# Storage of the transposed gated LoRA activations during the pair stage of a fused AdaLN + clustered FFN kernel

A Trainium2 kernel in raw Bass, reviewed for correctness before it was run.

## The reference

~~~python
import numpy as np
import jax
import jax.numpy as jnp
def _softmax(x, axis=-1):
    return jax.nn.softmax(x, axis=axis)
def _gelu(x):
    return jax.nn.gelu(x, approximate=True)
def _silu(x):
    return jax.nn.silu(x)
def _sigmoid(x):
    return jax.nn.sigmoid(x)
def _layernorm(x, axis=-1, eps=1e-05):
    m = jnp.mean(x, axis=axis, keepdims=True)
    v = jnp.var(x, axis=axis, keepdims=True)
    return (x - m) / jnp.sqrt(v + eps)
def _scatter_add(tgt, idx, src, axis=0):
    return tgt.at[idx].add(src)
def _segment_sum(src, seg, n):
    return jax.ops.segment_sum(src, seg, n)
kernel_name = 'mk_adaln_ffn_d1_seqx_r4_1817b6'
def setup_inputs(seed: int=0):
    np.random.seed(seed)
    _w = jnp.asarray
    def _rec_inputs():
        import jax
        import jax.numpy as jnp
        _rk = jax.random.key(seed)
        x = -0.000125 + 0.9999 * jax.random.normal(jax.random.fold_in(_rk, 1), (8, 256, 1024), jnp.float32)
        _lenS = 256 - jax.random.randint(jax.random.fold_in(_rk, 7), (8,), 0, max(1, 256 // 4) + 1, jnp.int32)
        _lenS2 = 256 - jax.random.randint(jax.random.fold_in(_rk, 8), (8,), 0, max(1, 256 // 4) + 1, jnp.int32)
        itok_B_0_7 = jax.random.randint(jax.random.fold_in(_rk, 11), (8,), 0, 8, jnp.int32)
        return (x, itok_B_0_7)
    x, itok_B_0_7 = _rec_inputs()
    def _L0_cond_setup():
        import jax, jax.numpy as jnp
        import numpy as np
        TOP_K = 2
        LANG_BIAS = 5.0
        SCALING = 32.0 / 16.0
        LANGUAGE_PAD_ID = -1
        key = jax.random.key(seed)
        ks = jax.random.split(key, 6)
        B, T, D, O, E, R = (4, 512, 1024, 1024, 8, 16)
        x = jax.random.normal(ks[0], (B, T, D), dtype=jnp.float32)
        language_ids = jax.random.randint(ks[1], (B,), 0, E).astype(jnp.int64)
        W = jax.random.normal(ks[2], (O, D), dtype=jnp.float32) * (1.0 / np.sqrt(D))
        Wr = jax.random.normal(ks[3], (E, D), dtype=jnp.float32) * (1.0 / np.sqrt(D))
        A = jax.random.normal(ks[4], (E, R, D), dtype=jnp.float32) * (1.0 / np.sqrt(D))
        Bm = jax.random.normal(ks[5], (O, R), dtype=jnp.float32) * 0.0
        Bm = jnp.broadcast_to(Bm, (E, O, R)) + jax.random.normal(ks[5], (E, O, R), dtype=jnp.float32) * 0.02
        return {'x': x, 'language_ids': language_ids, 'W': W, 'Wr': Wr, 'A': A, 'B': Bm}
    _L0_cond_all = _L0_cond_setup()
    _L0_cond_in = {k: v for k, v in _L0_cond_all.items() if k in ('W', 'Wr', 'A', 'B')}
    del _L0_cond_all
    def _L0_ffn_setup():
        import jax, jax.numpy as jnp
        import numpy as np
        IN_F = 1024
        OUT_F = 1024
        N_CLUSTERS = 64
        THRESHOLD = 0.01
        TEMPERATURE = 0.1
        BATCH, SEQ = (4, 512)
        key = jax.random.key(seed)
        k1, k2, k3, k4, k5 = jax.random.split(key, 5)
        s = 1.0 / np.sqrt(IN_F)
        return {'input': jax.random.normal(k1, (BATCH, SEQ, IN_F), dtype=jnp.float32), 'weight': jax.random.normal(k2, (OUT_F, IN_F), dtype=jnp.float32) * s, 'bias': jax.random.uniform(k3, (OUT_F,), dtype=jnp.float32, minval=-s, maxval=s), 'centroids': jax.random.normal(k4, (N_CLUSTERS, IN_F), dtype=jnp.float32) * s, 'assignments': jax.random.randint(k5, (OUT_F,), 0, N_CLUSTERS, dtype=jnp.int32)}
    _L0_ffn_all = _L0_ffn_setup()
    _L0_ffn_in = {k: v for k, v in _L0_ffn_all.items() if k in ('weight', 'bias', 'centroids', 'assignments')}
    del _L0_ffn_all
    return {'x': x, 'itok_B_0_7': itok_B_0_7, 'L0_cond_W': _L0_cond_in['W'], 'L0_cond_Wr': _L0_cond_in['Wr'], 'L0_cond_A': _L0_cond_in['A'], 'L0_cond_B': _L0_cond_in['B'], 'L0_ffn_weight': _L0_ffn_in['weight'], 'L0_ffn_bias': _L0_ffn_in['bias'], 'L0_ffn_centroids': _L0_ffn_in['centroids'], 'L0_ffn_assignments': _L0_ffn_in['assignments']}
def reference(x, itok_B_0_7, L0_cond_W, L0_cond_Wr, L0_cond_A, L0_cond_B, L0_ffn_weight, L0_ffn_bias, L0_ffn_centroids, L0_ffn_assignments):
    import jax
    import jax.numpy as jnp
    def _L0_cond_ref(x, language_ids, W, Wr, A, B):
        import jax, jax.numpy as jnp
        import numpy as np
        TOP_K = 2
        LANG_BIAS = 5.0
        SCALING = 32.0 / 16.0
        LANGUAGE_PAD_ID = -1
        base = jnp.einsum('btd,od->bto', x, W)
        E = Wr.shape[0]
        logits = jnp.einsum('btd,ed->bte', x.astype(jnp.float32), Wr.astype(jnp.float32))
        expert_targets = language_ids
        valid = expert_targets >= 0
        tgt = jnp.where(valid, expert_targets, 0)
        bias = jax.nn.one_hot(tgt, E, dtype=logits.dtype) * LANG_BIAS
        bias = jnp.where(valid[:, None], bias, 0.0)
        logits = logits + bias[:, None, :]
        topw, topi = jax.lax.top_k(logits, TOP_K)
        weights = jax.nn.softmax(topw, axis=-1)
        gates = jnp.sum(jax.nn.one_hot(topi, E, dtype=weights.dtype) * weights[..., None], axis=-2)
        gates = gates.astype(x.dtype)
        h = jnp.einsum('btd,erd->bter', x, A)
        lora_out = jnp.einsum('bter,bte,eor->bto', h, gates, B)
        return base + SCALING * lora_out
    def _L0_ffn_ref(input, weight, bias, centroids, assignments):
        import jax, jax.numpy as jnp
        import numpy as np
        IN_F = 1024
        OUT_F = 1024
        N_CLUSTERS = 64
        THRESHOLD = 0.01
        TEMPERATURE = 0.1
        BATCH, SEQ = (4, 512)
        shape = input.shape
        x = input.reshape(-1, shape[-1])
        dots = jax.nn.softmax(x @ centroids.T / TEMPERATURE, axis=-1)
        hits = dots > THRESHOLD
        query_sel = jnp.any(hits, axis=1)
        cluster_sel = jnp.any(hits, axis=0)
        row_sel = cluster_sel[assignments]
        dense = x @ weight.T + bias
        out = jnp.where(query_sel[:, None] & row_sel[None, :], dense, jnp.zeros((), dense.dtype))
        return out.reshape(*shape[:-1], -1)
    x = x + _L0_ffn_ref(_L0_cond_ref(x, itok_B_0_7, L0_cond_W, L0_cond_Wr, L0_cond_A, L0_cond_B), L0_ffn_weight, L0_ffn_bias, L0_ffn_centroids, L0_ffn_assignments)
    return x
_drawn_inputs = setup_inputs
def setup_inputs(seed=0):
    import zlib
    import numpy as np
    out = dict(_drawn_inputs(seed))
    spreads = {}
    factors = {'L0_cond_Wr': 4.992, 'L0_ffn_bias': 4.394}
    for name, (base, spread) in spreads.items():
        noise = np.random.default_rng([zlib.crc32(name.encode()), seed]).standard_normal(out[name].shape)
        drawn = base * np.exp(spread * noise) if base else spread * noise
        out[name] = jnp.asarray(drawn.astype(out[name].dtype))
    for name, factor in factors.items():
        out[name] = (out[name] * factor).astype(out[name].dtype)
    return out
~~~

## The kernel before

This version failed with a data race:

~~~text
PsumBankConflict: PSUM bank conflict (core 0): DVE READ(ps_out) and the earlier Activation READ(ps_out) both use PSUM bank 6, partitions 0-31, and nothing orders them: the earlier instruction is Activation instruction #48 and engine DVE is only synchronized with Activation instructions through #47. Two engines may not access one 2048-byte PSUM bank within the same 32-partition quadrant at the same time, reads included and whether or not their bytes overlap (here partitions 0-127 on Activation and 0-127 on DVE): the bank is one single-ported RAM per partition and the hardware does not arbitrate. On trn2 the NEFF runs to completion and NRT reports TRAINIUM_NC_ERROR_TYPE_PSUM_COLLISION (NRT_EXEC_COMPLETED_WITH_ERR, code 1004), a colliding read can return corrupted data and a colliding Activation or DVE write is mostly dropped; measured for every pairing of a PE write, an Activation read or write and a DVE read or write in one block, clean across quadrants and across banks. Order the two with a semaphore wait, or put them on different banks. (neuron-cc's scheduler fences such pairs, in a pass concourse does not run; Tile serializes the accesses to each PSUM bank.)
Prior Instruction I-446 : ACT Activation out=[dt.float32@hgt_all_set:R[Activation_tmp_444][[2048, 128], [1, 256]]] in=[dt.float32@ps_out_set+1024:[[2048, 128], [1, 256]], 0, 1, 0] func=ActivationFunctionType.Copy  update:S[hgt_stored]++1
[cut]
~~~

~~~python
from contextlib import ExitStack
import concourse.bass as bass
from concourse import mybir
ALU = mybir.AluOpType
ACT = mybir.ActivationFunctionType
AX_X = mybir.AxisListType.X
F32 = mybir.dt.float32
F32R = mybir.dt.float32r
BF16 = mybir.dt.bfloat16
I32 = mybir.dt.int32
U32 = mybir.dt.uint32
P = 128
HALF = 512
LANG_BIAS = 5.0
SCALING = 2.0
THRESHOLD = 0.01
TEMPERATURE = 0.1
def adaln_ffn_kernel(nc, x, ids, W, Wr, A, B, V, bias, cent, assign, out):
    NB, S, D = x.shape
    O = W.shape[0]
    E, R, _ = A.shape
    C = cent.shape[0]
    FO = V.shape[0]
    ER = E * R
    T = NB * S
    NT = T // P
    NPAIR = NT // 2
    KD = D // P
    KO = O // P
    NV = FO // P
    AW = ER + E
    AWG = AW + C
    PAIRS_PER_LOOP = 2
    NLOOP = NPAIR // PAIRS_PER_LOOP
    TURN_V = 1
    TURN_PAIR = TURN_V + NV
    TURN_MAIN = TURN_PAIR + NT
    assert S == 2 * P and ER == P and KD == KO == NV == NPAIR == 8 and FO == 2 * HALF and C <= P
    x_t = x.rearrange("b s d -> (b s) d")
    out_t = out.rearrange("b s d -> (b s) d")
    W_t = W.rearrange("(p j) d -> p j d", j=KO)
    B_t = B.rearrange("e (p j) r -> p e (j r)", j=KO)
    def b_view(raw):
        return raw[:].rearrange("p (e a) b -> p e (a b)", e=E)
    def b_raw_view(raw):
        return raw[:].rearrange("p e (j r) -> p j e r", r=R)
    def b_split_view(split):
        return split[:].rearrange("p j (e r) -> p j e r", r=R)
    with ExitStack() as ctx:
        def sb(name, shape, dt, stack=ctx):
            return stack.enter_context(nc.sbuf_tensor(name, shape, dt))
        def sem(name):
            return ctx.enter_context(nc.semaphore(name))
        ident = sb("ident", [P, P], F32)
        aw_hi = sb("aw_hi", [P, KD, AWG], F32R)
        aw_lo = sb("aw_lo", [P, KD, AWG], F32R)
        gb_hi = sb("gb_hi", [P, C], F32R)
        gb_lo = sb("gb_lo", [P, C], F32R)
        xraw = [sb(f"xraw{b}", [P, D], F32) for b in range(2)]
        xt_hi = [sb("xt0_hi", [P, KD, P], F32R), None]
        xt_lo = [sb("xt0_lo", [P, KD, P], F32R), None]
        hgt_all = sb("hgt_all", [P, T], F32)
        onehot_a = sb("onehot_a", [C, FO], BF16)
        iota8 = sb("iota8", [P, E], F32)
        pidx = sb("pidx", [P, 1], F32)
        lang_bias = sb("lang_bias", [P, NB, E], F32)
        ones_b = sb("ones_b", [P, P], BF16)
        hit_sum = sb("hit_sum", [P, 2, C], F32)
        hit_b = sb("hit_b", [P, 2, C], BF16)
        csel = sb("csel", [C, P], BF16)
        qsel = sb("qsel", [P, NT], F32)
        rl = sb("rl", [P, 2, E], F32)
        m8 = sb("m8", [P, 2, 8], F32)
        idx8 = sb("idx8", [P, 2, 8], U32)
        diff = sb("diff", [P, 2], F32)
        e2 = sb("e2", [P, 2], F32)
        den = sb("den", [P, 2], F32)
        wts = sb("wts", [P, 2, 2], F32)
        pick = sb("pick", [P, 2, 2, E], F32)
        gates = sb("gates", [P, 2, E], F32)
        hg = sb("hg", [P, 2, ER], F32)
        mx = sb("mx", [P, 2], F32)
        negb = sb("negb", [P, 2], F32)
        ex = sb("ex", [P, 2, C], F32)
        esum = sb("esum", [P, 2], F32)
        rsum = sb("rsum", [P, 2], F32)
        hits = sb("hits", [P, 2, C], F32)
        with ExitStack() as early:
            a_raw = sb("a_raw", [ER, D], F32, early)
            wr_raw = sb("wr_raw", [E, D], F32, early)
            cent_raw = sb("cent_raw", [C, O], F32, early)
            vraw = [sb(f"vraw{b}", [P, O], F32, early) for b in range(2)]
            ids_raw = sb("ids_raw", [P, NB], I32, early)
            as_raw = sb("as_raw", [C, FO], I32, early)
            as_neg = sb("as_neg", [C, FO], F32, early)
            as_wrap = sb("as_wrap", [C, FO], F32, early)
            as_idx = sb("as_idx", [C, FO], F32, early)
        g_hi = sb("g_hi", [P, KD + 1, FO], F32R)
        g_lo = sb("g_lo", [P, KD + 1, FO], F32R)
        with ExitStack() as middle:
            vt_hi = sb("vt_hi", [P, KO, FO], F32R, middle)
            vt_lo = sb("vt_lo", [P, KO, FO], F32R, middle)
            wraw = [sb(f"wraw{b}", [P, KO, P], F32, middle) for b in range(2)]
            w_hi = [sb(f"w{b}_hi", [P, KO, P], F32R, middle) for b in range(2)]
            w_lo = [sb(f"w{b}_lo", [P, KO, P], F32R, middle) for b in range(2)]
            with ExitStack() as first:
                ct_hi = sb("ct_hi", [P, KO, C], F32R, first)
                ct_lo = sb("ct_lo", [P, KO, C], F32R, first)
            hgt_hi = sb("hgt_hi", [P, 2 * P], F32R, middle)
            hgt_lo = sb("hgt_lo", [P, 2 * P], F32R, middle)
        xt_hi[1] = sb("xt1_hi", [P, KD, P], F32R)
        xt_lo[1] = sb("xt1_lo", [P, KD, P], F32R)
        hx_hi = [sb(f"hx{b}_hi", [P, P], F32R) for b in range(2)]
        hx_lo = [sb(f"hx{b}_lo", [P, P], F32R) for b in range(2)]
        bias_row = sb("bias_row", [P, FO], F32)
        mask_row = sb("mask_row", [P, FO], F32)
        dense = sb("dense", [P, FO], F32)
        masked = [sb(f"masked{b}", [P, FO], F32) for b in range(2)]
        result = [sb(f"result{b}", [P, FO], F32) for b in range(2)]
        ps_turn = ctx.enter_context(nc.psum_tensor("ps_turn", [P, 2, HALF], F32))
        ps_aw = ctx.enter_context(nc.psum_tensor("ps_aw", [P, 2, HALF], F32))
        ps_out = ctx.enter_context(nc.psum_tensor("ps_out", [P, 2, FO], F32))
        ps_g = ps_out[:, 0, :]
        ps_hgt = ps_out[:, 1, 0:2 * P]
        small_landed = sem("small_landed")
        assign_landed = sem("assign_landed")
        bias_landed = sem("bias_landed")
        w_landed = [sem(f"w_landed{b}") for b in range(2)]
        v_landed = [sem(f"v_landed{b}") for b in range(2)]
        x_landed = [sem(f"x_landed{b}") for b in range(2)]
        out_stored = [sem(f"out_stored{b}") for b in range(2)]
        const_ready = sem("const_ready")
        setup_step = sem("setup_step")
        small_turned = sem("small_turned")
        small_hi = sem("small_hi")
        small_lo = sem("small_lo")
        turned = [sem(f"turned{h}") for h in range(2)]
        turn_hi = [sem(f"turn_hi{h}") for h in range(2)]
        turn_lo = [sem(f"turn_lo{h}") for h in range(2)]
        w_hi_done = [sem(f"w_hi_done{b}") for b in range(2)]
        w_lo_done = [sem(f"w_lo_done{b}") for b in range(2)]
        gc_ready = [sem(f"gc_ready{b}") for b in range(2)]
        gc_hi = [sem(f"gc_hi{b}") for b in range(2)]
        gc_lo = [sem(f"gc_lo{b}") for b in range(2)]
        g_ready = [sem(f"g_ready{c}") for c in range(2)]
        g_hi_done = [sem(f"g_hi_done{c}") for c in range(2)]
        g_lo_done = [sem(f"g_lo_done{c}") for c in range(2)]
        aw_ready = [sem(f"aw_ready{c}") for c in range(2)]
        router = sem("router")
        e2_ready = sem("e2_ready")
        gates_ready = sem("gates_ready")
        hg_ready = sem("hg_ready")
        hgt_ready = sem("hgt_ready")
        hgt_stored = sem("hgt_stored")
        hgt_hi_done = sem("hgt_hi_done")
        hgt_lo_done = sem("hgt_lo_done")
        logits_ready = sem("logits_ready")
        soft = sem("soft")
        exp_done = sem("exp_done")
        hit_ready = sem("hit_ready")
        count_ready = sem("count_ready")
        csel_ready = sem("csel_ready")
        mask_ready = sem("mask_ready")
        mask_done = sem("mask_done")
        hx_hi_done = sem("hx_hi_done")
        hx_lo_done = sem("hx_lo_done")
        main_ready = [sem(f"main_ready{b}") for b in range(2)]
        added = [sem(f"added{b}") for b in range(2)]
        masked_done = [sem(f"masked_done{b}") for b in range(2)]
        result_done = [sem(f"result_done{b}") for b in range(2)]
        ROUTER_STEPS = 13
        SOFT_STEPS = 7
        block = ctx.enter_context(nc.Block())
        @block.sync
        def _(sp):
            sp.dma_start(a_raw[:], A.rearrange("e r d -> (e r) d")).then_inc(small_landed, 16)
            sp.dma_start(wr_raw[:], Wr).then_inc(small_landed, 16)
            sp.dma_start(cent_raw[:], cent).then_inc(small_landed, 16)
            def load_w(buf, visit, d):
                sp.wait_ge(w_hi_done[buf], visit)
                sp.wait_ge(w_lo_done[buf], visit)
                sp.dma_start(wraw[buf][:], W_t[:, :, bass.ts(d, P)]).then_inc(w_landed[buf], 16)
            def load_b(buf, visit):
                sp.wait_ge(w_hi_done[buf], visit)
                sp.wait_ge(w_lo_done[buf], visit)
                sp.dma_start(b_view(wraw[buf]), B_t).then_inc(w_landed[buf], 16)
            def load_v(buf, block):
                sp.dma_start(vraw[buf][:], V[bass.ts(block, P), :]).then_inc(v_landed[buf], 16)
            def load_x(buf, tile):
                sp.dma_start(xraw[buf][:], x_t[bass.ts(tile, P), :]).then_inc(x_landed[buf], 16)
            for s in range(2):
                load_w(s, 0, s)
                load_v(s, s)
            sp.dma_start(ids_raw[:], ids.partition_broadcast(P)).then_inc(assign_landed, 16)
            sp.dma_start(as_raw[:], assign.partition_broadcast(C)).then_inc(assign_landed, 16)
            with sp.Fori(1, NLOOP) as i:
                for s in range(2):
                    load_w(s, i, 2 * i + s)
                    sp.wait_ge(turned[1], TURN_V + 2 * i + s - 1)
                    load_v(s, 2 * i + s)
            load_b(0, NLOOP)
            load_w(1, NLOOP, 0)
            load_x(0, 0)
            load_x(1, 1)
            def stage2(i, s, last):
                if last:
                    load_b(1, NLOOP + 4)
                else:
                    load_w(s, NLOOP + 1 + i, 2 * i + s + 1)
                for c in range(2):
                    sp.wait_ge(turned[1], TURN_PAIR + 4 * i + 2 * s + 1 + c)
                    load_x(c, c if last else 4 * i + 2 * s + 2 + c)
            with sp.Fori(0, NLOOP - 1) as i:
                for s in range(2):
                    stage2(i, s, False)
            stage2(NLOOP - 1, 0, False)
            stage2(NLOOP - 1, 1, True)
            sp.wait_ge(g_ready[1], KD + 1)
            sp.dma_start(bias_row[:], bias.partition_broadcast(P)).then_inc(bias_landed, 16)
            def stage3(i, b, last):
                sp.wait_ge(result_done[b], i + 1)
                sp.dma_start(out_t[bass.ts(2 * i + b, P), :], result[b][:]).then_inc(out_stored[b], 16)
                if not last:
                    sp.wait_ge(turned[1], TURN_MAIN + 2 * i + b + 1)
                    load_x(b, 2 * i + 2 + b)
            with sp.Fori(0, NPAIR - 1) as i:
                for b in range(2):
                    stage3(i, b, False)
            for b in range(2):
                stage3(NPAIR - 1, b, True)
            for b in range(2):
                sp.wait_ge(out_stored[b], 16 * NPAIR)
        @block.gpsimd
        def _(pool):
            nc.gpsimd.memset(ident[:], 0.0).then_inc(const_ready, 1)
            pool.wait_ge(const_ready, 1)
            nc.gpsimd.affine_select(out=ident[:], in_=ident[:], compare_op=ALU.not_equal, fill=1.0, base=0,
                                    pattern=[[-1, P]], channel_multiplier=1).then_inc(const_ready, 1)
            nc.gpsimd.iota(iota8[:], [[1, E]], base=0, channel_multiplier=0,
                           allow_small_or_imprecise_dtypes=True).then_inc(const_ready, 1)
            nc.gpsimd.iota(pidx[:], [[0, 1]], base=0, channel_multiplier=1,
                           allow_small_or_imprecise_dtypes=True).then_inc(const_ready, 1)
            nc.gpsimd.memset(ones_b[:], 1.0).then_inc(const_ready, 1)
            with pool.Fori(0, NPAIR) as i:
                for b in range(2):
                    pool.wait_ge(masked_done[b], i + 1)
                    pool.wait_ge(x_landed[b], 16 * (NPAIR + 1 + i))
                    pool.wait_ge(out_stored[b], 16 * i)
                    nc.gpsimd.tensor_tensor(result[b][:], masked[b][:], xraw[b][:],
                                            ALU.add).then_inc(result_done[b], 1)
        @block.scalar
        def _(act):
            def copy(dst, src):
                return nc.scalar.activation(dst, src, ACT.Copy)
            def turn_to(dst_of_half, turn):
                for h in range(2):
                    act.wait_ge(turned[h], turn + 1)
                    copy(dst_of_half(h), ps_turn[:, h, :].rearrange("p (k t) -> p k t", t=P)).then_inc(turn_hi[h], 1)
            def split_w(buf, visit, is_b=False):
                act.wait_ge(w_landed[buf], 16 * (visit + 1))
                if is_b:
                    copy(b_split_view(w_hi[buf]), b_raw_view(wraw[buf])).then_inc(w_hi_done[buf], 1)
                else:
                    copy(w_hi[buf][:], wraw[buf][:]).then_inc(w_hi_done[buf], 1)
            def xt_half(b):
                return lambda h: xt_hi[b][:, 4 * h:4 * h + 4, :]
            turn_to(lambda h: aw_hi[:, 4 * h:4 * h + 4, 0:ER], 0)
            act.wait_ge(small_turned, 2)
            copy(aw_hi[:, :, ER:AW], ps_aw[:, 0, 0:KD * E].rearrange("p (k e) -> p k e", e=E)).then_inc(small_hi, 1)
            copy(ct_hi[:], ps_aw[:, 1, 0:KO * C].rearrange("p (k c) -> p k c", c=C)).then_inc(small_hi, 1)
            def centroid_block(s, visit, dst):
                act.wait_ge(gc_ready[s], visit + 1)
                copy(dst, ps_aw[:, s, 0:C]).then_inc(gc_hi[s], 1)
            with act.Fori(0, NLOOP) as i:
                for s in range(2):
                    act.wait_ge(gc_ready[s], i)
                    split_w(s, i)
                    centroid_block(s, i, aw_hi[:, bass.ds(2 * i + s, 1), AW:AWG].rearrange("p a c -> p (a c)"))
                    turn_to(lambda h: vt_hi[:, 4 * h:4 * h + 4, bass.ts(2 * i + s, P)], TURN_V + 2 * i + s)
            act.wait_ge(gc_ready[0], NLOOP)
            split_w(0, NLOOP, is_b=True)
            centroid_block(0, NLOOP, gb_hi[:])
            act.wait_ge(gc_ready[1], NLOOP)
            split_w(1, NLOOP)
            def g_half(c, m):
                act.wait_ge(g_ready[c], m + 1)
                copy(g_hi[:, bass.ds(m, 1), c * HALF:(c + 1) * HALF].rearrange("p a f -> p (a f)"),
                     ps_g[:, c * HALF:(c + 1) * HALF]).then_inc(g_hi_done[c], 1)
            def stage2(i, s, last):
                n = 2 * i + s
                act.wait_ge(aw_ready[1], n)
                turn_to(xt_half(0), TURN_PAIR + 2 * n)
                act.wait_ge(gc_ready[0], NLOOP + 1)
                act.wait_ge(g_ready[1], n)
                split_w(s, NLOOP + 1 + i, is_b=last)
                act.wait_ge(aw_ready[0], n + 1)
                turn_to(xt_half(0), TURN_PAIR + 2 * n + 1)
                g_half(0, n)
                act.wait_ge(router, ROUTER_STEPS * n + 7)
                nc.scalar.activation(e2[:], diff[:], ACT.Exp).then_inc(e2_ready, 1)
                act.wait_ge(hgt_ready, n + 1)
                copy(hgt_hi[:], ps_hgt).then_inc(hgt_hi_done, 1)
                copy(hgt_all[:, bass.ts(n, 2 * P)], ps_hgt).then_inc(hgt_stored, 1)
                g_half(1, n)
                act.wait_ge(logits_ready, n + 1)
                act.wait_ge(soft, SOFT_STEPS * n + 2)
                for c in range(2):
                    nc.scalar.activation(ex[:, c, :], ps_aw[:, c, AW:AWG], ACT.Exp, bias=negb[:, c:c + 1],
                                         scale=1.0 / TEMPERATURE, accum_out=esum[:, c:c + 1]).then_inc(exp_done, 1)
            with act.Fori(0, NLOOP - 1) as i:
                for s in range(2):
                    stage2(i, s, False)
            stage2(NLOOP - 1, 0, False)
            stage2(NLOOP - 1, 1, True)
            def split_hg(b, tile):
                copy(hx_hi[b][:], hgt_all[:, bass.ts(tile, P)]).then_inc(hx_hi_done, 1)
            act.wait_ge(aw_ready[1], NPAIR)
            turn_to(xt_half(0), TURN_MAIN)
            g_half(0, KD)
            g_half(1, KD)
            act.wait_ge(hgt_stored, NPAIR)
            split_hg(0, 0)
            act.wait_ge(mask_ready, 1)
            copy(mask_row[:].rearrange("p (c f) -> p c f", c=2), ps_aw[:]).then_inc(mask_done, 1)
            with act.Fori(0, NPAIR - 1) as i:
                act.wait_ge(main_ready[1], i)
                turn_to(xt_half(1), TURN_MAIN + 2 * i + 1)
                split_hg(1, 2 * i + 1)
                act.wait_ge(main_ready[0], i + 1)
                turn_to(xt_half(0), TURN_MAIN + 2 * i + 2)
                split_hg(0, 2 * i + 2)
            act.wait_ge(main_ready[1], NPAIR - 1)
            turn_to(xt_half(1), TURN_MAIN + NT - 1)
            split_hg(1, NT - 1)
        @block.vector
        def _(dve):
            def rest(dst, src, hi):
                return nc.vector.tensor_tensor(dst, src, hi.bitcast(F32), ALU.subtract)
            def turn_to(hi_of_half, lo_of_half, turn):
                for h in range(2):
                    dve.wait_ge(turn_hi[h], turn + 1)
                    rest(lo_of_half(h), ps_turn[:, h, :].rearrange("p (k t) -> p k t", t=P),
                         hi_of_half(h)).then_inc(turn_lo[h], 1)
            def split_w(buf, visit, is_b=False):
                dve.wait_ge(w_hi_done[buf], visit + 1)
                if is_b:
                    rest(b_split_view(w_lo[buf]), b_raw_view(wraw[buf]),
                         b_split_view(w_hi[buf])).then_inc(w_lo_done[buf], 1)
                else:
                    rest(w_lo[buf][:], wraw[buf][:], w_hi[buf][:]).then_inc(w_lo_done[buf], 1)
            def turn_x(b, turn):
                turn_to(lambda h: xt_hi[b][:, 4 * h:4 * h + 4, :], lambda h: xt_lo[b][:, 4 * h:4 * h + 4, :], turn)
            turn_to(lambda h: aw_hi[:, 4 * h:4 * h + 4, 0:ER], lambda h: aw_lo[:, 4 * h:4 * h + 4, 0:ER], 0)
            dve.wait_ge(small_hi, 1)
            rest(aw_lo[:, :, ER:AW], ps_aw[:, 0, 0:KD * E].rearrange("p (k e) -> p k e", e=E),
                 aw_hi[:, :, ER:AW]).then_inc(small_lo, 1)
            dve.wait_ge(small_hi, 2)
            rest(ct_lo[:], ps_aw[:, 1, 0:KO * C].rearrange("p (k c) -> p k c", c=C),
                 ct_hi[:]).then_inc(small_lo, 1)
            def centroid_block(s, visit, hi, lo):
                dve.wait_ge(gc_hi[s], visit + 1)
                rest(lo, ps_aw[:, s, 0:C], hi).then_inc(gc_lo[s], 1)
            with dve.Fori(0, NLOOP) as i:
                for s in range(2):
                    split_w(s, i)
                    centroid_block(s, i, aw_hi[:, bass.ds(2 * i + s, 1), AW:AWG].rearrange("p a c -> p (a c)"),
                                   aw_lo[:, bass.ds(2 * i + s, 1), AW:AWG].rearrange("p a c -> p (a c)"))
                    turn_to(lambda h: vt_hi[:, 4 * h:4 * h + 4, bass.ts(2 * i + s, P)],
                            lambda h: vt_lo[:, 4 * h:4 * h + 4, bass.ts(2 * i + s, P)], TURN_V + 2 * i + s)
            split_w(0, NLOOP, is_b=True)
            centroid_block(0, NLOOP, gb_hi[:], gb_lo[:])
            dve.wait_ge(const_ready, 5)
            dve.wait_ge(assign_landed, 32)
            nc.vector.memset(hit_sum[:], 0.0).then_inc(setup_step, 1)
            nc.vector.tensor_tensor(lang_bias[:], ids_raw[:].unsqueeze(2).broadcast_to([P, NB, E]),
                                    iota8[:].unsqueeze(1).broadcast_to([P, NB, E]),
                                    ALU.is_equal).then_inc(setup_step, 1)
            nc.vector.tensor_scalar(as_neg[:], as_raw[:], 0.0, float(C), ALU.is_lt, ALU.mult).then_inc(setup_step, 1)
            dve.wait_ge(setup_step, 3)
            nc.vector.tensor_scalar(lang_bias[:], lang_bias[:], LANG_BIAS, None, ALU.mult).then_inc(setup_step, 1)
            nc.vector.tensor_tensor(as_wrap[:], as_raw[:], as_neg[:], ALU.add).then_inc(setup_step, 1)
            dve.wait_ge(setup_step, 5)
            nc.vector.tensor_scalar(as_idx[:], as_wrap[:], 0.0, float(C - 1), ALU.max, ALU.min).then_inc(setup_step, 1)
            dve.wait_ge(setup_step, 6)
            nc.vector.tensor_scalar(onehot_a[:], as_idx[:], pidx[0:C, :], None, ALU.is_equal).then_inc(setup_step, 1)
            dve.wait_ge(setup_step, 7)
            split_w(1, NLOOP)
            def g_half(c, m):
                dve.wait_ge(g_hi_done[c], m + 1)
                at = (slice(None), bass.ds(m, 1), slice(c * HALF, (c + 1) * HALF))
                rest(g_lo[at].rearrange("p a f -> p (a f)"), ps_g[:, c * HALF:(c + 1) * HALF],
                     g_hi[at].rearrange("p a f -> p (a f)")).then_inc(g_lo_done[c], 1)
            def route(n):
                base = ROUTER_STEPS * n
                dve.wait_ge(aw_ready[1], n + 1)
                def biased(c):
                    nc.vector.tensor_tensor(rl[:, c, :], ps_aw[:, c, ER:AW],
                                            lang_bias[:, bass.ds(n, 1), :].rearrange("p a e -> p (a e)"),
                                            ALU.add).then_inc(router, 1)
                def gap(c):
                    nc.vector.tensor_tensor(diff[:, c:c + 1], m8[:, c, 1:2], m8[:, c, 0:1],
                                            ALU.subtract).then_inc(router, 1)
                biased(0)
                dve.wait_ge(router, base + 1)
                biased(1)
                nc.vector.max(m8[:, 0, :], rl[:, 0, :]).then_inc(router, 1)
                dve.wait_ge(router, base + 3)
                gap(0)
                nc.vector.max(m8[:, 1, :], rl[:, 1, :]).then_inc(router, 1)
                nc.vector.max_index(idx8[:, 0, :], m8[:, 0, :], rl[:, 0, :]).then_inc(router, 1)
                dve.wait_ge(router, base + 5)
                gap(1)
                nc.vector.max_index(idx8[:, 1, :], m8[:, 1, :], rl[:, 1, :]).then_inc(router, 1)
                dve.wait_ge(router, base + 8)
                nc.vector.tensor_tensor(pick[:], iota8[:].unsqueeze(1).unsqueeze(1).broadcast_to([P, 2, 2, E]),
                                        idx8[:, :, 0:2].unsqueeze(3).broadcast_to([P, 2, 2, E]),
                                        ALU.is_equal).then_inc(router, 1)
                dve.wait_ge(e2_ready, n + 1)
                nc.vector.tensor_scalar(den[:], e2[:], 1.0, 1.0 / SCALING, ALU.add, ALU.mult).then_inc(router, 1)
                dve.wait_ge(router, base + 10)
                nc.vector.reciprocal(wts[:, :, 0], den[:]).then_inc(router, 1)
                dve.wait_ge(router, base + 11)
                nc.vector.tensor_tensor(wts[:, :, 1], wts[:, :, 0], e2[:], ALU.mult).then_inc(router, 1)
                dve.wait_ge(router, base + 12)
                nc.vector.tensor_tensor(pick[:], pick[:], wts[:].unsqueeze(3).broadcast_to([P, 2, 2, E]),
                                        ALU.mult).then_inc(router, 1)
                dve.wait_ge(router, base + 13)
                nc.vector.tensor_tensor(gates[:], pick[:, :, 0, :], pick[:, :, 1, :],
                                        ALU.add).then_inc(gates_ready, 1)
                dve.wait_ge(gates_ready, n + 1)
                nc.vector.tensor_tensor(hg[:].rearrange("p c (e r) -> p c e r", r=R),
                                        ps_aw[:, :, 0:ER].rearrange("p c (e r) -> p c e r", r=R),
                                        gates[:].unsqueeze(3).broadcast_to([P, 2, E, R]),
                                        ALU.mult).then_inc(hg_ready, 1)
            def softmax_hits(n):
                base = SOFT_STEPS * n
                dve.wait_ge(logits_ready, n + 1)
                nc.vector.tensor_reduce(mx[:], ps_aw[:, :, AW:AWG], AX_X, ALU.max).then_inc(soft, 1)
                dve.wait_ge(soft, base + 1)
                nc.vector.tensor_scalar(negb[:], mx[:], -1.0 / TEMPERATURE, None, ALU.mult).then_inc(soft, 1)
                dve.wait_ge(exp_done, 2 * n + 2)
                nc.vector.reciprocal(rsum[:], esum[:]).then_inc(soft, 1)
                dve.wait_ge(soft, base + 3)
                for c in range(2):
                    nc.vector.tensor_scalar(hits[:, c, :], ex[:, c, :], rsum[:, c:c + 1], THRESHOLD,
                                            ALU.mult, ALU.is_gt).then_inc(soft, 1)
                dve.wait_ge(soft, base + 5)
                nc.vector.tensor_reduce(qsel[:, bass.ts(n, 2)], hits[:], AX_X, ALU.max).then_inc(soft, 1)
                nc.vector.tensor_tensor(hit_sum[:], hit_sum[:], hits[:], ALU.add).then_inc(soft, 1)
            def stage2(i, s, last):
                n = 2 * i + s
                turn_x(0, TURN_PAIR + 2 * n)
                split_w(s, NLOOP + 1 + i, is_b=last)
                turn_x(0, TURN_PAIR + 2 * n + 1)
                g_half(0, n)
                route(n)
                dve.wait_ge(hgt_hi_done, n + 1)
                rest(hgt_lo[:], ps_hgt, hgt_hi[:]).then_inc(hgt_lo_done, 1)
                g_half(1, n)
                softmax_hits(n)
            with dve.Fori(0, NLOOP - 1) as i:
                for s in range(2):
                    stage2(i, s, False)
            stage2(NLOOP - 1, 0, False)
            stage2(NLOOP - 1, 1, True)
            dve.wait_ge(soft, SOFT_STEPS * NPAIR)
            nc.vector.tensor_copy(hit_b[:], hit_sum[:]).then_inc(hit_ready, 1)
            def split_hg(b, tile):
                dve.wait_ge(hx_hi_done, tile + 1)
                rest(hx_lo[b][:], hgt_all[:, bass.ts(tile, P)], hx_hi[b][:]).then_inc(hx_lo_done, 1)
            def finish(b, i):
                tile = 2 * i + b
                dve.wait_ge(main_ready[b], i + 1)
                nc.vector.tensor_tensor(dense[:], ps_out[:, b, :], bias_row[:], ALU.add).then_inc(added[b], 1)
                dve.wait_ge(added[b], i + 1)
                dve.wait_ge(result_done[b], i)
                nc.vector.scalar_tensor_tensor(out=masked[b][:], in0=dense[:], scalar=qsel[:, bass.ds(tile, 1)],
                                               in1=mask_row[:], op0=ALU.mult, op1=ALU.mult).then_inc(masked_done[b], 1)
            turn_x(0, TURN_MAIN)
            g_half(0, KD)
            dve.wait_ge(count_ready, 1)
            nc.vector.tensor_scalar(csel[:], ps_aw[0:C, 0, 0:P], 0.0, None, ALU.is_gt).then_inc(csel_ready, 1)
            g_half(1, KD)
            split_hg(0, 0)
            dve.wait_ge(mask_done, 1)
            dve.wait_ge(bias_landed, 16)
            with dve.Fori(0, NPAIR - 1) as i:
                turn_x(1, TURN_MAIN + 2 * i + 1)
                split_hg(1, 2 * i + 1)
                finish(0, i)
                turn_x(0, TURN_MAIN + 2 * i + 2)
                split_hg(0, 2 * i + 2)
                finish(1, i)
            turn_x(1, TURN_MAIN + NT - 1)
            split_hg(1, NT - 1)
            for b in range(2):
                finish(b, NPAIR - 1)
        @block.tensor
        def _(pe):
            def turn(src_of_k, number):
                for h in range(2):
                    if not (isinstance(number, int) and number == 0):
                        pe.wait_ge(turn_lo[h], number)
                    for k in range(4):
                        last = nc.tensor.transpose(ps_turn[:, h, k * P:(k + 1) * P], src_of_k(4 * h + k), ident[:])
                    last.then_inc(turned[h], 1)
            def product(dst, left, right, j0=0, j1=KO, of=KO):
                for j in range(j0, j1):
                    l_hi, l_lo = left(j)
                    r_hi, r_lo = right(j)
                    nc.tensor.matmul(dst, l_hi, r_hi, start=(j == 0), stop=False)
                    nc.tensor.matmul(dst, l_hi, r_lo, start=False, stop=False)
                    last = nc.tensor.matmul(dst, l_lo, r_hi, start=False, stop=(j == of - 1))
                return last
            pe.wait_ge(const_ready, 2)
            pe.wait_ge(small_landed, 48)
            turn(lambda k: a_raw[:, k * P:(k + 1) * P], 0)
            for k in range(KD):
                last = nc.tensor.transpose(ps_aw[:, 0, k * E:(k + 1) * E], wr_raw[:, k * P:(k + 1) * P],
                                           ident[0:E, 0:E])
            last.then_inc(small_turned, 1)
            for j in range(KO):
                last = nc.tensor.transpose(ps_aw[:, 1, j * C:(j + 1) * C], cent_raw[:, j::KO], ident[0:C, 0:C])
            last.then_inc(small_turned, 1)
            def w_block(buf):
                return lambda j: (w_hi[buf][:, j, :], w_lo[buf][:, j, :])
            def centroid_block(buf, visit):
                pe.wait_ge(w_lo_done[buf], visit + 1)
                pe.wait_ge(gc_lo[buf], visit)
                last = product(ps_aw[:, buf, 0:C], w_block(buf), lambda j: (ct_hi[:, j, :], ct_lo[:, j, :]))
                last.then_inc(gc_ready[buf], 1)
            pe.wait_ge(small_lo, 2)
            with pe.Fori(0, NLOOP) as i:
                for s in range(2):
                    centroid_block(s, i)
                    pe.wait_ge(v_landed[s], 16 * (i + 1))
                    turn(lambda k: vraw[s][:, k::KO], TURN_V + 2 * i + s)
            centroid_block(0, NLOOP)
            def g_part(buf, c, j0, j1):
                return product(ps_g[:, c * HALF:(c + 1) * HALF], w_block(buf),
                               lambda j: (vt_hi[:, j, c * HALF:(c + 1) * HALF], vt_lo[:, j, c * HALF:(c + 1) * HALF]),
                               j0, j1)
            def token_product(c, number):
                for h in range(2):
                    pe.wait_ge(turn_lo[h], number + 1)
                last = product(ps_aw[:, c, 0:AWG], lambda k: (xt_hi[0][:, k, :], xt_lo[0][:, k, :]),
                               lambda k: (aw_hi[:, k, :], aw_lo[:, k, :]))
                last.then_inc(aw_ready[c], 1)
            def turn_tile(b, visit, number):
                pe.wait_ge(x_landed[b], 16 * (visit + 1))
                turn(lambda k: xraw[b][:, k * P:(k + 1) * P], number)
            for h in range(2):
                pe.wait_ge(turn_lo[h], TURN_PAIR)
                pe.wait_ge(gc_lo[h], NLOOP + 1 - h)
            def stage2(i, s):
                n = 2 * i + s
                buf = 1 - s
                turn_tile(0, n, TURN_PAIR + 2 * n)
                pe.wait_ge(w_lo_done[buf], NLOOP + 1 + i if buf else NLOOP + 2 + i)
                pe.wait_ge(g_lo_done[0], n)
                g_part(buf, 0, 0, 6)
                pe.wait_ge(exp_done, 2 * n)
                token_product(0, TURN_PAIR + 2 * n)
                turn_tile(1, n, TURN_PAIR + 2 * n + 1)
                g_part(buf, 0, 6, KO).then_inc(g_ready[0], 1)
                pe.wait_ge(g_lo_done[1], n)
                g_part(buf, 1, 0, 2)
                token_product(1, TURN_PAIR + 2 * n + 1)
                g_part(buf, 1, 2, 7)
                pe.wait_ge(hg_ready, n + 1)
                pe.wait_ge(hgt_lo_done, n)
                pe.wait_ge(hgt_stored, n)
                for c in range(2):
                    last = nc.tensor.transpose(ps_hgt[:, c * P:(c + 1) * P], hg[:, c, :], ident[:])
                last.then_inc(hgt_ready, 1)
                g_part(buf, 1, 7, KO).then_inc(g_ready[1], 1)
                pe.wait_ge(hgt_lo_done, n + 1)
                for c in range(2):
                    for hl, gb in ((hgt_hi, gb_hi), (hgt_hi, gb_lo), (hgt_lo, gb_hi)):
                        last = nc.tensor.matmul(ps_aw[:, c, AW:AWG], hl[:, c * P:(c + 1) * P], gb[:],
                                                start=False, stop=True, skip_group_check=True)
                last.then_inc(logits_ready, 1)
            with pe.Fori(0, NLOOP) as i:
                for s in range(2):
                    stage2(i, s)
            turn_tile(0, NPAIR, TURN_MAIN)
            pe.wait_ge(w_lo_done[1], NLOOP + 5)
            pe.wait_ge(g_lo_done[0], KD)
            g_part(1, 0, 0, KO).then_inc(g_ready[0], 1)
            pe.wait_ge(hit_ready, 1)
            pe.wait_ge(exp_done, NT)
            for c in range(2):
                last = nc.tensor.matmul(ps_aw[0:C, 0, 0:P], hit_b[:, c, :], ones_b[:], start=(c == 0), stop=(c == 1))
            last.then_inc(count_ready, 1)
            pe.wait_ge(g_lo_done[1], KD)
            g_part(1, 1, 0, KO).then_inc(g_ready[1], 1)
            pe.wait_ge(csel_ready, 1)
            for c in range(2):
                last = nc.tensor.matmul(ps_aw[:, c, :], csel[:], onehot_a[:, c * HALF:(c + 1) * HALF],
                                        start=True, stop=True)
            last.then_inc(mask_ready, 1)
            def main_tile(b, i, tile, turn_next):
                for h in range(2):
                    pe.wait_ge(turn_lo[h], TURN_MAIN + tile + 1)
                pe.wait_ge(hx_lo_done, tile + 1)
                pe.wait_ge(added[b], i)
                for k in range(KD + 1):
                    l_hi = xt_hi[b][:, k, :] if k < KD else hx_hi[b][:]
                    l_lo = xt_lo[b][:, k, :] if k < KD else hx_lo[b][:]
                    first, final = k == 0, k == KD
                    for g in (g_hi, g_lo):
                        for c in range(2):
                            nc.tensor.matmul(ps_out[:, b, c * HALF:(c + 1) * HALF], l_hi,
                                             g[:, k, c * HALF:(c + 1) * HALF], start=first and g is g_hi, stop=False)
                    for c in range(2):
                        last = nc.tensor.matmul(ps_out[:, b, c * HALF:(c + 1) * HALF], l_lo,
                                                g_hi[:, k, c * HALF:(c + 1) * HALF], start=False, stop=final)
                    if k == 5 and turn_next:
                        turn_tile(1 - b, NPAIR + i + b, TURN_MAIN + tile + 1)
                last.then_inc(main_ready[b], 1)
            for c in range(2):
                pe.wait_ge(g_lo_done[c], KD + 1)
            pe.wait_ge(hgt_stored, NPAIR)
            with pe.Fori(0, NPAIR - 1) as i:
                for b in range(2):
                    main_tile(b, i, 2 * i + b, True)
            main_tile(0, NPAIR - 1, NT - 2, True)
            main_tile(1, NPAIR - 1, NT - 1, False)
_INS = ["x", "itok_B_0_7", "L0_cond_W", "L0_cond_Wr", "L0_cond_A", "L0_cond_B",
        "L0_ffn_weight", "L0_ffn_bias", "L0_ffn_centroids", "L0_ffn_assignments"]
def kernel(**inputs):
    import numpy as np
    import concourse.bacc as bacc
    from concourse.bass_utils import run_bass_kernel_spmd
    nc = bacc.Bacc("TRN2", target_bir_lowering=False, num_devices=1)
    arrays, args = {}, []
    for name in _INS:
        a = np.ascontiguousarray(inputs[name])
        arrays[f"in_{name}"] = a
        args.append(nc.dram_tensor(f"in_{name}", a.shape, mybir.dt.from_np(a.dtype), kind="ExternalInput").ap())
    shape = inputs["x"].shape
    out = nc.dram_tensor("out_0", shape, F32, kind="ExternalOutput").ap()
    adaln_ffn_kernel(nc, *args, out)
    r = run_bass_kernel_spmd(nc, [arrays], core_ids=[0])
    return r.results[0]["out_0"]
~~~

## The change

The kernel folds the conditioning weights and the FFN weight into one matrix `g`, computes router, LoRA and centroid logits per pair of token tiles, then runs a main pass over all tiles with masks and residual. For each pair, the gated LoRA activations are transposed into `ps_hgt` and split into `hgt_hi` and `hgt_lo`, and a full fp32 copy is kept in `hgt_all` for the main pass. This version makes that copy on the Vector engine, directly after it computes `hgt_lo` from the same PSUM bytes. The Scalar engine then reads the bank once, and its existing `hgt_hi_done` signal orders the two engines.

~~~diff
--- before.py
+++ after.py
@@ -299,9 +299,8 @@
                 act.wait_ge(router, ROUTER_STEPS * n + 7)
                 nc.scalar.activation(e2[:], diff[:], ACT.Exp).then_inc(e2_ready, 1)
                 act.wait_ge(hgt_ready, n + 1)
                 copy(hgt_hi[:], ps_hgt).then_inc(hgt_hi_done, 1)
-                copy(hgt_all[:, bass.ts(n, 2 * P)], ps_hgt).then_inc(hgt_stored, 1)
                 g_half(1, n)
                 act.wait_ge(logits_ready, n + 1)
                 act.wait_ge(soft, SOFT_STEPS * n + 2)
                 for c in range(2):
@@ -455,8 +454,9 @@
                 g_half(0, n)
                 route(n)
                 dve.wait_ge(hgt_hi_done, n + 1)
                 rest(hgt_lo[:], ps_hgt, hgt_hi[:]).then_inc(hgt_lo_done, 1)
+                nc.vector.tensor_copy(hgt_all[:, bass.ts(n, 2 * P)], ps_hgt).then_inc(hgt_stored, 1)
                 g_half(1, n)
                 softmax_hits(n)
             with dve.Fori(0, NLOOP - 1) as i:
                 for s in range(2):
~~~

## The check

The check is the build for the chip, then a run in the instruction-level simulator with its race detector on. The run must end, and the outputs must be finite and agree with the reference within bounds. The ways it can end:

A. it passes
B. a data race: two accesses to the same memory (SBUF, PSUM or DRAM) that nothing orders, a PSUM bank conflict among them
C. a semaphore race: a wait that different increments can meet, or an increment or clear that is not ordered with a wait and can change what the wait sees
D. deadlock or hang: instructions wait on each other for ever, whether the build finds the cycle, the simulator stops, or the run times out
E. NaN or inf turns up in an output or on the way
F. wrong values: finite, but they differ from the reference by more than the check allows
G. a read of memory that was never written or still holds another tile's data, or an access out of bounds
H. the build refuses the kernel: no space, an operand or instruction that the hardware rules do not allow, or a check of the builder such as low-precision accumulation
I. the chip stops the program with an error

## The review, before the run

**The bank that conflicted.** `ps_hgt = ps_out[:, 1, 0:2 * P]` lies in PSUM bank 6.
- PE writes it by transposes, then `hgt_ready`.
- ACT reads it once, in `copy(hgt_hi[:], ps_hgt)`, which increments `hgt_hi_done`.
- DVE waits `hgt_hi_done, n + 1`, then runs `rest(hgt_lo...)` and the new `tensor_copy`.

No ACT access to the bank remains after the signal, so the reported pair is gone. The PSUM page of the Trainium skill counts two reads by different engines on one bank and quadrant as a collision. The two remaining DVE reads share one engine.

**Reuse of bank 6.** At pair n PE waits `hgt_lo_done, n` and `hgt_stored, n` before the next transposes. `hgt_stored` now rises once per pair on DVE, after the copy, and reaches 8. The main pass waits `hgt_stored, NPAIR` before `main_tile(1, ...)` writes banks 6 and 7.

**`hgt_all`.** DVE writes columns 256n to 256n+255. ACT waits `hgt_stored, NPAIR` before `split_hg(0, 0)`. DVE's later reads follow `hx_hi_done`, so DVE to ACT to DVE is closed. The copy is fp32 to fp32 with equal shapes, and DVE may read PSUM.

**Deadlock.** The copy adds no wait. DVE reaches it before any PE or ACT wait on that count can block DVE.

**Paths the earlier run stopped short of:**
- `hgt_hi`: ACT rewrites it after `logits_ready` of the previous pair and `hgt_ready`, itself behind `hgt_lo_done, n`. `hgt_lo` is rewritten after `logits_ready` too.
- Logits: columns 136..199 of banks 2 and 3 were written by `token_product`, so the `start=False` matmuls accumulate. PE first waits `hgt_lo_done, n + 1`, which follows the gated multiply's reads.
- `ps_aw`: the max follows `logits_ready`, exp follows `soft` at 7n+2, and PE rewrites after `exp_done, 2 * n`.
- `ps_g`: banks 4 and 5 go ACT, DVE, PE through `g_hi_done` and `g_lo_done`. `ps_turn` does the same through `turn_hi` and `turn_lo`.
- Counts: router has 13 steps and softmax 7. The final `soft` wait is 56. `x_landed` gets 9 + 7 = 16 loads per buffer, so the last wait of 256 is met. `w_lo_done[1]` reaches 9.
- Weight buffers: `w_hi[s]` is overwritten after `g_ready[1], n`; for n = 0, `gc_ready[0], NLOOP + 1` covers buffer 0.
- Overlaid SBUF: `g_hi` and `g_lo` cover the early tensors, all consumed before `w_lo_done[1]` lets the first block run. The late buffers lie over `vt_hi` and `vt_lo`. `bias_row` waits `g_ready[1], KD + 1`; the others follow that point through `g_half(1, KD)`, `mask_ready` or the main pass.
- Mask: PE overwrites bank 2 after `csel_ready`; ACT copies it after `mask_ready`. PSUM is fully written there.
- Main pass: `ps_out[:, b]` is reused after `added[b]`, `masked[b]` after `result_done[b]`, `result[b]` after `out_stored[b]`, and `xt_hi[b]` after `main_ready[b]`.

**Least trusted place.** `dense` is one buffer for both `finish(0, ...)` and `finish(1, ...)`. In the loop, the multiply's read of `dense` reaches the next write through `masked_done`, Pool, `result_done`, the x load, PE's turn and `main_ready`.

In the tail, `main_tile(1, NPAIR - 1, NT - 1, False)` makes no turn. The write in `finish(1, 7)` therefore follows the read in `finish(0, 7)` by DVE program order alone. This is a write after a read on one in-order engine. The hazard measured on the VectorE page of the Trainium skill is a read after a write, and every such case here has a semaphore wait. The double write of `dense` is covered by `added[0]`.

**Numerics.** Three-product hi/lo splits keep logits close to fp32. A row's maximum softmax over 64 clusters is at least 1/64, above 0.01, so `qsel` is always 1. `den` carries the factor 2 of `SCALING`. No NaN source is visible.

**Build.** DVE already uses `bass.ts(n, 2)` slices of the same loop register. SBUF allocation is unchanged.

Chances: A 0.87, B 0.06, C 0.01, D 0.015, E 0.005, F 0.02, G 0.01, H 0.005, I 0.005.

Forecast: A

## The result

The version failed with a data race.

~~~text
RaceCondition: Single-core race (core 0)
WRITE(dense) without proper synchronization with prior op READ(dense) which is DVE instruction #376, but this WRITE is only synchronized with DVE instructions through #375.
Prior Instruction I-1196 : DVE TensorScalarPtr wait:S[result_done0]>=7 out=[dt.float32@masked0_set:[[1024, 128], [1, 1024]]] in=[dt.float32@dense_set:[[1024, 128], [1, 1024]], dt.float32@qsel_set+14:[[16, 128], [1, 1]], dt.float32@mask_row_set:[[1024, 128], [1, 1024]]] op0=AluOpType.mult reverse0=False op1=AluOpType.mult reverse1=False apply_transpose=False is_tensor_scalar_addr=False is_scalar_tensor_tensor=True is_tensor_tensor_scan=False negate_second_output=False  update:S[masked_done0]++1
Current Instruction I-1198 : DVE TensorTensor wait:S[main_ready1]>=8 out=[dt.float32@dense_set:[[1024, 128], [1, 1024]]] in=[dt.float32@ps_out_set+1024:[[2048, 128], [1, 1024]], dt.float32@bias_row_set:[[1024, 128], [1, 1024]]] op=AluOpType.add  update:S[added1]++1
~~~

## The repair

A later version passed the same check. Against the failing version:

~~~diff
--- before.py
+++ after.py
@@ -470,6 +470,7 @@
                 rest(hx_lo[b][:], hgt_all[:, bass.ts(tile, P)], hx_hi[b][:]).then_inc(hx_lo_done, 1)
             def finish(b, i):
                 tile = 2 * i + b
+                dve.wait_ge(masked_done[1 - b], i + b)
                 dve.wait_ge(main_ready[b], i + 1)
                 nc.vector.tensor_tensor(dense[:], ps_out[:, b, :], bias_row[:], ALU.add).then_inc(added[b], 1)
                 dve.wait_ge(added[b], i + 1)
~~~

## Why

**The fault.** `finish` uses one `dense` buffer for both values of `b`. The add writes it (`nc.vector.tensor_tensor(dense[:], ps_out[:, b, :], ...)`) and the `scalar_tensor_tensor` reads it (`in0=dense[:]`). The wait on `added[b]` orders that read after its own add. Nothing in `finish` orders the next add after that read.

**Which trip.** The prior instruction waits `result_done0` >= 7, writes `masked0` and reads `qsel_set+14`. Column 14 is `tile = 2 * i + b` with i = 7, b = 0, so it is the multiply of `finish(0, NPAIR - 1)`. The current instruction waits `main_ready1` >= 8 and reads `ps_out_set+1024`. That is the add of `finish(1, NPAIR - 1)`.

**What DVE knows at that write.** The add waits only for `main_ready[1]` to reach 8. `main_tile(1, NPAIR - 1, NT - 1, False)` needs `turn_lo`, `hx_lo_done` 16 and `added[1]` 7, and none of these follows the multiply of `finish(0, 7)`. The last DVE knowledge comes from `dve.wait_ge(added[b], i + 1)`, which covers the add just before the multiply. This fits "synchronized with DVE instructions through #375", with the multiply as #376, though the message does not name #375.

**Why earlier trips are clean.**
- In the loop, `finish(0, i)` raises `masked_done[0]` to i + 1, Pool then raises `result_done[0]`, and `stage3(i, 0, False)` issues `load_x(0, 2 * i + 2)` after it.
- `main_tile(1, i, ..., True)` turns that tile at k == 5, behind `x_landed[0]`. So `main_ready[1]` at i + 1 follows the read of `dense`.
- The mirror chain orders `finish(0, i + 1)` after `finish(1, i)`. It reaches the tail through `main_tile(0, NPAIR - 1, NT - 2, True)`, which turns tile 15.
- Only the last `main_tile` has `turn_next` False, and there the accidental chain ends.

**The change has no part in it.** Moving the `hgt_all` copy to DVE touches `ps_hgt`, `hgt_all` and `hgt_stored` only. The version before stopped in the pair stage at the bank conflict, so its run never reached these lines. The new run passed that place and ended at the tail, which shows that the bank conflict was cured.

**The repair.** The single added line is `dve.wait_ge(masked_done[1 - b], i + b)`.
- For `finish(1, 7)` it waits `masked_done[0]` >= 8. Only the multiply of `finish(0, 7)` supplies the eighth increment, and that increment is attached to the reading instruction.
- For `finish(1, i)` it waits for i + 1 on `masked_done[0]`. For `finish(0, i)` it waits for i on `masked_done[1]`, which is zero on the first trip.
- Each count comes from a multiply earlier in DVE order, so the wait cannot hold itself up.
- In the loop it repeats an order that the long chain already gave. For the add of `finish(1, 7)` it is the only semaphore order; `finish(0, 7)` already had the mirror chain.

This is a real order on the buffer, not a silenced check: the write now starts after the completion signal of the read. The later version differs by this line alone and passed, which settles the cause. Two `dense` buffers would also remove the overlap between the two halves of the tail (not run).

No run shows wrong numbers from the unordered pair; the tool stopped on the missing order.

## On a chip

Harm is unlikely but not excluded, and no chip run is shown. The VectorE page of the Trainium skill measures stale data for an unwaited same-engine read after a write, and measures nothing for a write in one instruction after a read in an earlier one. By the code, the 54 matmuls of the last `main_tile` come after the signal that releases `finish(0, 7)`, so the add and the multiply of `finish(0, 7)` have that long to finish; this is timing, not an order.

## The review in hindsight

The review found the exact pair and then dismissed it. It wrote that the write in `finish(1, 7)` "follows the read in `finish(0, 7)` by DVE program order alone", and closed this with "This is a write after a read on one in-order engine". It gave B a chance of 0.06.

The step that went wrong is the inference from a measured read-after-write hazard to the safety of the opposite order. That program order on one engine satisfies the race detector was assumed, not checked.

The code pointed the other way. Elsewhere DVE's reuse of its own buffers is ordered by counts. `hits` is rewritten only after `dve.wait_ge(soft, base + 3)`; with 7 steps per pair, that count cannot be met before both reads of the previous pair have signalled. The review itself showed that `dense` had such a chain on every trip except the last, and that asymmetry should have counted as a missing wait.

Its reasoning about the changed lines held: the bank conflict did not return, and `hgt_stored` ordered the reuse of bank 6 and the reads of `hgt_all` as it said.

## What to carry to other kernels

For a scratch buffer reused on one engine, look for a completion wait that covers the last read before the next write; the race detector here did not accept program order. Check the peeled last trips of a software pipeline on their own, because an order that comes by way of prefetches and other engines ends where the prefetch ends. After an early failure is repaired, review the lines that the failed run never reached as if they were new.
